# A change to a kernel

A Trainium2 kernel in raw Bass. Each change is traced through the code before it is run; then its result is given, and at the end why.

## The inputs

From the reference program:

~~~python
kernel_name = 'mk_adj_preln_d1_adj_r2_78daf7'
_drawn_inputs = setup_inputs
def setup_inputs(seed: int=0):
    np.random.seed(seed)
    _w = jnp.asarray
    def _rec_inputs():
        import jax
        import jax.numpy as jnp
        _gk = jax.random.key(seed)
        x = -0.0002928 + 1 * jax.random.normal(jax.random.fold_in(_gk, 1), (4096, 256), jnp.float32)
        _a = jax.random.bernoulli(jax.random.fold_in(_gk, 2), 0.000488281, (4096, 4096))
        _a = jnp.logical_or(_a, jnp.swapaxes(_a, -1, -2))
        _a = jnp.logical_or(_a, jnp.eye(4096, dtype=bool))
        adj = _a.astype(jnp.int32)
        return (x, adj)
    x, adj = _rec_inputs()
    def _L0_gnn_setup():
        import jax, jax.numpy as jnp
        import numpy as np
        N_X, N_NEIGH, D_IN, D_HID, D_OUT = (4096, 4096, 256, 32, 128)
        NEG_BIG = -9000000000000000.0
        key = jax.random.key(seed)
        ks = jax.random.split(key, 16)
        s_in = 1.0 / np.sqrt(D_IN)
        s_hid = 1.0 / np.sqrt(D_HID)
        return {'x': jax.random.normal(ks[0], (N_X, D_IN), jnp.float32), 'neigh': jax.random.normal(ks[1], (N_NEIGH, D_IN), jnp.float32), 'adj': jax.random.randint(ks[2], (N_X, N_NEIGH), 0, 2, jnp.int32), 'Wx1': jax.random.uniform(ks[3], (D_IN, D_HID), jnp.float32, -s_in, s_in), 'bx1': jnp.zeros((D_HID,), jnp.float32), 'Wx2': jax.random.uniform(ks[4], (D_HID, D_HID), jnp.float32, -s_hid, s_hid), 'bx2': jnp.zeros((D_HID,), jnp.float32), 'Wn1': jax.random.uniform(ks[5], (D_IN, D_HID), jnp.float32, -s_in, s_in), 'bn1': jnp.zeros((D_HID,), jnp.float32), 'Wn2': jax.random.uniform(ks[6], (D_HID, D_HID), jnp.float32, -s_hid, s_hid), 'bn2': jnp.zeros((D_HID,), jnp.float32), 'Wv': jax.random.uniform(ks[7], (D_IN, D_OUT), jnp.float32, -s_in, s_in), 'bv': jnp.zeros((D_OUT,), jnp.float32), 'Wfx': jax.random.uniform(ks[8], (D_IN, D_OUT), jnp.float32, -s_in, s_in), 'bfx': jnp.zeros((D_OUT,), jnp.float32)}
    _L0_gnn_all = _L0_gnn_setup()
    _L0_gnn_in = {k: v for k, v in _L0_gnn_all.items() if k in ('neigh', 'Wx1', 'bx1', 'Wx2', 'bx2', 'Wn1', 'bn1', 'Wn2', 'bn2', 'Wv', 'bv', 'Wfx', 'bfx')}
    del _L0_gnn_all
    return {'x': x, 'adj': adj, 'L0_gnn_neigh': _L0_gnn_in['neigh'], 'L0_gnn_Wx1': _L0_gnn_in['Wx1'], 'L0_gnn_bx1': _L0_gnn_in['bx1'], 'L0_gnn_Wx2': _L0_gnn_in['Wx2'], 'L0_gnn_bx2': _L0_gnn_in['bx2'], 'L0_gnn_Wn1': _L0_gnn_in['Wn1'], 'L0_gnn_bn1': _L0_gnn_in['bn1'], 'L0_gnn_Wn2': _L0_gnn_in['Wn2'], 'L0_gnn_bn2': _L0_gnn_in['bn2'], 'L0_gnn_Wv': _L0_gnn_in['Wv'], 'L0_gnn_bv': _L0_gnn_in['bv'], 'L0_gnn_Wfx': _L0_gnn_in['Wfx'], 'L0_gnn_bfx': _L0_gnn_in['bfx']}
def setup_inputs(seed=0):
    import zlib
    import numpy as np
    out = dict(_drawn_inputs(seed))
    spreads = {'L0_gnn_bx1': (0.0, 2.0),
     'L0_gnn_bx2': (0.0, 0.585),
     'L0_gnn_bn1': (0.0, 2.0),
     'L0_gnn_bn2': (0.0, 2.0),
     'L0_gnn_bv': (0.0, 0.1),
     'L0_gnn_bfx': (0.0, 0.1)}
    factors = {'L0_gnn_Wx1': 8.0, 'L0_gnn_Wx2': 8.0, 'L0_gnn_Wn1': 8.0, 'L0_gnn_Wn2': 8.0}
    for name, (base, spread) in spreads.items():
        noise = np.random.default_rng([zlib.crc32(name.encode()), seed]).standard_normal(out[name].shape)
        drawn = base * np.exp(spread * noise) if base else spread * noise
        out[name] = jnp.asarray(drawn.astype(out[name].dtype))
    for name, factor in factors.items():
        out[name] = (out[name] * factor).astype(out[name].dtype)
    return out
~~~

## The kernel

This version passes the check below. Parts that the changes do not touch are left out, as marked.

~~~python
from contextlib import ExitStack
import concourse.bass as bass
from concourse import mybir
FP32 = mybir.dt.float32
FP32R = mybir.dt.float32r
BF16 = mybir.dt.bfloat16
INT32 = mybir.dt.int32
ALU = mybir.AluOpType
ACT = mybir.ActivationFunctionType
AX = mybir.AxisListType
P = 128
N_X, N_NEIGH, D_IN, D_HID, D_OUT = 4096, 4096, 256, 32, 128
KT = D_IN // P
BANK = 512
GROUP = BANK
TILES = GROUP // P
GROUPS = N_X // GROUP
NEIGH_GROUPS = N_NEIGH // GROUP
CHUNK = 2 * BANK
CHUNKS = N_NEIGH // CHUNK
STEPS = GROUPS * TILES * CHUNKS
GSTEPS = TILES * CHUNKS
BLOCKS = N_NEIGH // P
# ... lines 24 to 27 left out
LOAD = 2
ADJ_RING = 4
# ... lines 30 to 34 left out
WIDE_IN = 16 * 2
EXP_LAG = CHUNKS + 1
HALF = 2 * CHUNK
HALVES = N_NEIGH // HALF
BACK_LAG = GSTEPS + 3
# ... lines 40 to 45 stand in the diff
X_NORM = (1, 1, 3, 3)
X_TURN = 6
X_FIRST = 8
X_TANH = 11
X_SECOND = 12
X_STACK = 13
# ... lines 52 to 58 stand in the diff
NEWTON_OPS = 2 + 4 * NEWTON
def build(nc, x, adj, neigh, wx1, bx1, wx2, bx2, wn1, bn1, wn2, bn2, wv, bv, wfx, bfx, out):
    with ExitStack() as ctx:
        def sb(name, shape, dt):
            return ctx.enter_context(nc.sbuf_tensor(name, shape, dt))
        def sem(name):
            return ctx.enter_context(nc.semaphore(name))
        scores = sb("scores", [P, 2 * TILES, N_NEIGH], FP32)
        neib = sb("neib", [P, N_NEIGH], FP32R)
        v_hi = sb("v_hi", [P, BLOCKS, D_OUT], FP32R)
        v_lo = sb("v_lo", [P, BLOCKS, D_OUT], FP32R)
        adj_in = sb("adj_in", [P, ADJ_RING, CHUNK], BF16)
# ... lines 71 to 78 left out
        x_rows_t = sb("x_rows_t", [P, KT, GROUP], FP32)
        w_fx = sb("w_fx", [P, KT, D_OUT], FP32)
        b_fx = sb("b_fx", [P, 1, D_OUT], FP32)
# ... lines 82 to 89 stand in the diff
        w1_x = sb("w1_x", [P, KT, D_HID], FP32)
        w2_x = sb("w2_x", [D_HID, P], FP32)
        b1 = sb("b1", [P, 2], FP32)
        b2 = sb("b2", [P, 2], FP32)
# ... lines 94 to 106 left out
        rows = scratch(4, 0, 2, TILES, D_IN)
        hidden = scratch(4, 2048, 2, GROUP)
        w1_n = scratch(4, 3072, KT, P)
        w2_n = scratch(4, 3328, D_HID)
        x_ahead = scratch(5, 3072, TILES, D_IN)
        w_v = scratch(5, 0, KT, D_OUT)
        hidden_stack = pt_hi[:, 0:2, :]
        w2_stack = pt_lo[:, 0, 0:P]
        rows_t = scores[:, 6:8, :].rearrange("p a (g n) -> p (a g) n", n=KT * GROUP)
# ... lines 116 to 123 stand in the diff
        made = sem("made")
        fills = sem("fills")
        turned = sem("turned")
        turned_out = sem("turned_out")
        first_done = sem("first_done")
        hidden_done = sem("hidden_done")
        hidden_hi, hidden_lo = sem("hidden_hi"), sem("hidden_lo")
        w2_hi, w2_done = sem("w2_hi"), sem("w2_done")
        wide_done = sem("wide_done")
        second_done = sem("second_done")
        att_hi, att_out = sem("att_hi"), sem("att_out")
        v_hi_done, v_lo_done = sem("v_hi_done"), sem("v_lo_done")
# ... lines 136 to 138 left out
        x_rows_in, x_ahead_in = sem("x_rows_in"), sem("x_ahead_in")
# ... lines 140 to 142 left out
        x_turned, x_turned_out = sem("x_turned"), sem("x_turned_out")
# ... lines 144 to 146 left out
        adj_ready = [sem(f"adj_ready{i}") for i in range(ADJ_RING // LOAD)]
# ... lines 148 to 151 left out
        leaked = sem("leaked")
        top_done = sem("top_done")
        exp_done = sem("exp_done")
# ... lines 155 to 159 left out
        row_sum_done, sums_done = sem("row_sum_done"), sem("sums_done")
# ... lines 161 to 164 left out
        def wait(engine, semaphore, value):
            if value > 0:
                engine.wait_ge(semaphore, value)
        def x_due(s, stage):
            e = (s - stage) // GSTEPS + 1
            return e if (s - stage) % GSTEPS == 0 and 1 <= e < GROUPS else 0
# ... lines 171 to 183 stand in the diff
        def _(sp):
            x_tiles = x.rearrange("(t p) d -> p t d", p=P)
            neigh_tiles = neigh.rearrange("(t p) d -> p t d", p=P)
            out_tiles = out.rearrange("(t p) d -> p t d", p=P)
            def load_neigh(e):
                par = e % 2
                sp.dma_start(rows[:, par], neigh_tiles[:, bass.ds(e * TILES, TILES), :]).then_inc(rows_in[par], 16)
            def load_x_rows(e):
                sp.dma_start(x_rows[:, :, :], x_tiles[:, bass.ds(e * TILES, TILES), :]).then_inc(x_rows_in, 16)
            def load_x_left(g):
                sp.dma_start(x_left.rearrange("p (t d) -> p t d", d=D_OUT),
                             x_tiles[:, bass.ds(g * TILES, TILES), 0:D_OUT]).then_inc(x_left_in, 16)
# ... lines 196 to 201 stand in the diff
                             wn1[k * P:(k + 1) * P, :].rearrange("p (r h) -> p r h", r=1).to_broadcast(
# ... lines 203 to 233 stand in the diff
                             x_left.rearrange("p (t d) -> p t d", d=D_OUT)).then_inc(left_out, 16)
            def step(s):
# ... lines 236 to 242 stand in the diff
                if e := x_due(s, X_LEFT_LOAD):
                    sp.wait_ge(left_out, 16 * e)
                    load_x_left(e)
                if (s - FIN_LAG - 2) % GSTEPS == 0 and s >= FIN_LAG + 2:
                    g0 = (s - FIN_LAG - 2) // GSTEPS
                    g = g0
                    sp.wait_ge(right_done, g + 1)
                    sp.dma_start(out_tiles[:, bass.ds(g * TILES, TILES), D_OUT:2 * D_OUT],
                                 x_right[:, :, :]).then_inc(right_out, 16)
                    if g0 < GROUPS - 1:
                        sp.wait_ge(right_out, 16 * (g + 1))
                        load_x_right(g + 1)
# ... lines 255 to 262 left out
        def _(pool):
# ... lines 264 to 270 left out
            def left_sum(e, h):
                pool.wait_ge(x_left_in, 16 * (e + 1))
                half = x_left.rearrange("p (t d) -> p t d", d=D_OUT)[:, h * TILES // 2:(h + 1) * TILES // 2]
                pool.tensor_tensor(half, half, b_fx[:, :, :].to_broadcast([P, TILES // 2, D_OUT]), ALU.add).then_inc(
                    x_summed, 1)
            def right_sum(g, h):
                pool.wait_ge(x_right_in, 16 * (g + 1))
                half = x_right[:, h * TILES // 2:(h + 1) * TILES // 2, :]
                pool.tensor_tensor(half, half, b_v[:, :, :].to_broadcast([P, TILES // 2, D_OUT]), ALU.add).then_inc(
                    right_summed, 1)
            def rstd_of(e, i):
# ... lines 282 to 292 left out
                else:
                    done = done + 2 + 4 * (i - 1)
                    pool.wait_ge(newton, done)
                    pool.tensor_tensor(factor[:, :], rstd[:, :], rstd[:, :], ALU.mult).then_inc(newton, 1)
                    pool.wait_ge(newton, done + 1)
                    pool.tensor_tensor(factor[:, :], factor[:, :], var_eps[:, :], ALU.mult).then_inc(newton, 1)
                    pool.wait_ge(newton, done + 2)
                    pool.sem_inc(pool_joined, 1)
                    pool.tensor_scalar(factor[:, :], factor[:, :], -0.5, 1.5, ALU.mult, ALU.add).then_inc(newton, 1)
                    pool.wait_ge(newton, done + 3)
# ... lines 303 to 323 stand in the diff
                    pool.wait_ge(risen, s + 1)
                    half = scores[:, parity * TILES + tile, c * CHUNK + BANK:(c + 1) * CHUNK]
                    pool.tensor_tensor(half, half, mask[:, s % MASK_RING, BANK:CHUNK], ALU.add).then_inc(masked, 1)
# ... lines 327 to 333 stand in the diff
                for i in range(2):
                    if (g := right_due(s - i)) is not None:
                        right_sum(g, i)
                for i in range(NEWTON + 1):
                    if e := x_due(s, X_RSTD[i]):
                        rstd_of(e, i)
            for s in range(END):
# ... lines 341 to 368 stand in the diff
                    wait(act, x_wide, e)
                act.activation(x_rows_t[:, k, :], bank, ACT.Relu).then_inc(x_turned_out, 1)
            def x_tanh(e, bank):
# ... lines 372 to 381 stand in the diff
                    return
                j = 2 * b + u
                act.wait_ge(block_turned, j + 1)
                if b == 0:
                    act.wait_ge(second_done, NEIGH_GROUPS)
                if 2 * b + u >= HI_RING:
                    act.wait_ge(block_used, j - HI_RING + 1)
                act.activation(pt_hi[:, (2 * b + u) % HI_RING], pt[:, u], ACT.Copy).then_inc(hi_done, 1)
            def aggregate(s):
                b = s - COPY_LAG
                if b >= 0 and b % GSTEPS == 0 and b // GSTEPS < GROUPS:
                    g = b // GSTEPS
                    act.wait_ge(block_used, (g + 1) * BLOCKS)
                    wait(act, agg_turned, g)
                    act.wait_ge(x_second, min(GROUPS, g + 3))
                    act.activation(agg[:, :], pa[:, g % 2], ACT.Copy).then_inc(agg_out, 1)
            def rise(s):
                if s >= STEPS:
                    return
                parity, tile, c = chunk_of(s)
                act.wait_ge(scored, s + 1)
                if s == GSTEPS:
                    act.wait_ge(second_done, NEIGH_GROUPS)
                if s == GSTEPS + CHUNKS:
                    act.wait_ge(v_lo_done, NEIGH_GROUPS)
                if tile == 0 and s >= 2 * GSTEPS:
                    act.wait_ge(block_turned, (s // GSTEPS - 2) * BLOCKS + (c + 1) * BLOCKS // CHUNKS)
# ... lines 409 to 443 stand in the diff
                if rows_of_x is x_rows:
                    dve.wait_ge(x_rows_in, 16 * (e + 1))
                else:
                    dve.wait_ge(x_ahead_in, 16)
                wait(dve, aggr_done, e)
                dve.bn_stats(stats[:, i, :], rows_of_x[:, i, :]).then_inc(stats_done, 1)
            def x_aggr(e):
                dve.wait_ge(stats_done, TILES * (e + 1))
                wait(dve, x_normed, TILES * e)
                wait(dve, newton, NEWTON_OPS * e)
                dve.sem_inc(joined, 1)
# ... lines 455 to 492 stand in the diff
                dve.tensor_scalar(x_rows[:, i, :], x_rows[:, i, :], mean_var[:, i, 0:1],
                                  rstd[:, i:i + 1], ALU.subtract, ALU.mult).then_inc(x_normed, 1)
            def x_stack_high(e, par, bank):
                dve.wait_ge(x_second, e + 1)
                wait(dve, scored, GSTEPS * (e - 1))
                dve.tensor_scalar(xs[:, par, :], bank, b2[:, 1:2], None, ALU.add).then_inc(x_att_hi, 1)
            def x_stack_low(e, par, bank):
                dve.wait_ge(x_att_hi, e + 1)
                low = xs[P // 2:P, par, :]
                dve.scalar_tensor_tensor(low, bank[P // 2:P, :], b2[P // 2:P, 1:2], low.bitcast(FP32),
                                         ALU.add, ALU.subtract).then_inc(x_att, 1)
            def x_left_out(e, bank):
                dve.wait_ge(x_summed, 2 * (e + 1))
                dve.wait_ge(x_wide, e + 1)
# ... lines 507 to 513 stand in the diff
            x_aggr(0)
            dve.wait_ge(consts_in[0], CONSTS_IN[0])
            w2_wide = w2_stack.rearrange("p (c h) -> p c h", h=D_HID)
            w2_copies = w2_n.rearrange("p (c h) -> p c h", c=1).to_broadcast([P, P // D_HID, D_HID])
            dve.tensor_copy(w2_wide, w2_copies).then_inc(w2_hi, 1)
            dve.wait_ge(w2_hi, 1)
            for p in (D_HID, 3 * D_HID):
# ... lines 521 to 528 stand in the diff
                dve.wait_ge(adj_ready[n % ADJ_RING // LOAD], 16 * (n // ADJ_RING + 1))
                if n >= MASK_RING:
# ... lines 531 to 533 left out
                dve.tensor_scalar(mask[:, n % MASK_RING, :], adj_in[:, n % ADJ_RING, :], 0.0, MASKED, ALU.is_le,
                                  ALU.mult).then_inc(mask_done, 1)
# ... lines 536 to 547 left out
            def leak(s):
# ... lines 549 to 551 left out
                parity, tile, c = chunk_of(n)
                cols = scores[:, parity * TILES + tile, c * CHUNK:(c + 1) * CHUNK]
                dve.wait_ge(risen, n + 1)
# ... lines 555 to 582 stand in the diff
                        x_stats(e, i)
                    if e := x_due(s, X_NORM[i]):
                        x_normalise(e, i)
                if e := x_due(s, X_AGGR):
                    x_aggr(e)
                if e := x_due(s, X_STACK):
# ... lines 589 to 595 stand in the diff
            def close(s):
                b = s - SUM_LAG
                if b >= 0 and b % GSTEPS == 0 and b // GSTEPS < GROUPS:
                    g = b // GSTEPS
                    parity = g % 2
                    dve.wait_ge(exp_done, (g + 1) * TILES * HALVES)
# ... lines 602 to 609 left out
                if b >= 0 and b % GSTEPS < 2 and b // GSTEPS < GROUPS:
# ... lines 611 to 616 left out
                    for i in range(b % GSTEPS * TILES // 2, (b % GSTEPS + 1) * TILES // 2):
                        last = dve.scalar_tensor_tensor(
                            x_right[:, i, :], pa[:, parity, i * P:(i + 1) * P], inv_sum[:, parity, i:i + 1],
                            x_right[:, i, :], ALU.mult, ALU.add)
                    if b % GSTEPS == 1:
                        last.then_inc(right_done, 1)
            def step(s):
                if s < POOL_MASKS:
# ... lines 625 to 702 stand in the diff
                    last = pe.transpose(bank[:, i * P:(i + 1) * P], x_rows[:, i, k * P:(k + 1) * P], ident[:, :])
                last.then_inc(x_turned, 1)
            def x_first_layer(e, i, bank):
                h, k = i // KT, i % KT
                half = slice(h * BANK // 2, (h + 1) * BANK // 2)
                pe.wait_ge(x_turned_out, KT * (e + 1))
                last = pe.matmul(bank[0:D_HID, half], w1_x[:, k, :], x_rows_t[:, k, half],
                                 start=k == 0, stop=k == KT - 1)
                if i == 2 * KT - 1:
                    last.then_inc(x_first, 1)
# ... lines 713 to 718 left out
            def x_wide_layer(e, tiles, bank):
                pe.wait_ge(x_att, e + 1)
                for i in tiles:
                    for k in range(KT):
                        last = pe.matmul(bank[:, i * D_OUT:(i + 1) * D_OUT], x_rows_t[:, k, i * P:(i + 1) * P],
                                         w_fx[:, k, :], start=k == 0, stop=k == KT - 1)
                if i == TILES - 1:
                    last.then_inc(x_wide, 1)
# ... lines 727 to 736 stand in the diff
                k = s
                parity, tile, c = chunk_of(s)
                if h == 0:
# ... lines 740 to 747 stand in the diff
                on_pool = h == 1 and s >= POOL_MASKS
                if not on_pool:
                    pe.matmul(ps[:, s % 2, half], ident_bf16[:, :], mask[:, s % MASK_RING, half], start=True, stop=False)
                last = pe.matmul(ps[:, s % 2, half], xs[:, parity, tile * P:(tile + 1) * P],
                                 neib[:, c * CHUNK + h * BANK:c * CHUNK + (h + 1) * BANK], start=on_pool, stop=True)
                if h == 1:
                    last.then_inc(scored, 1)
            def turn(s, u):
                b = s - BACK_LAG
                if not 0 <= b < STEPS:
                    return
                parity = b // GSTEPS % 2
                n = 2 * (b % GSTEPS) + u
# ... lines 761 to 770 stand in the diff
                    last = pe.transpose(pt[:, u, i * P:(i + 1) * P],
                                        scores[:, parity * TILES + i, n * P:(n + 1) * P], ident[:, :])
                last.then_inc(block_turned, 1)
            def product(s, u):
                b2_ = 2 * (s - BACK_LAG) + u
                if not 0 <= b2_ < 2 * STEPS:
                    return
                j = b2_
# ... lines 779 to 784 stand in the diff
                    pe.wait_ge(left_done, min(GROUPS, g + 2))
                acc = pa[:, parity, :]
                pe.matmul(acc, v_hi[:, n, :], pt_hi[:, b2_ % HI_RING, :], start=n == 0, stop=False)
                pe.matmul(acc, v_lo[:, n, :], pt_hi[:, b2_ % HI_RING, :], start=False, stop=False)
                pe.matmul(acc, v_hi[:, n, :], pt_lo[:, b2_ % 2, :], start=False, stop=n == BLOCKS - 1).then_inc(
                    block_used, 1)
            def agg_turn(s):
                b = s - FIN_LAG
                if b >= 0 and b % GSTEPS == 0 and b // GSTEPS < GROUPS:
                    g = b // GSTEPS
                    pe.wait_ge(agg_out, g + 1)
                    for i in range(TILES):
# ... lines 797 to 805 stand in the diff
                    if e := x_due(s, X_TURN + i):
                        x_turn(e, i, x_bank(e))
                    if e := x_due(s, X_SECOND + i):
                        x_second_layer(e, i, x_bank(e))
                for i in range(2 * KT):
                    if e := x_due(s, X_FIRST + i):
                        x_first_layer(e, i, x_bank(e))
# ... lines 813 to 832 stand in the diff
    import numpy as np
    import concourse.bacc as bacc
# ... lines 835 to 844 left out
~~~

## The check

Each version is built for the chip and then run in the instruction-level simulator with its race detector on. The run must end, and the outputs must be finite and agree with the reference within bounds. A version can fail by a data race, a semaphore race, a deadlock, NaN or inf, wrong values, a read of memory that it has not written, or a refusal by the build. The simulator fills memory that was never written with NaN and refuses most reads of bytes that still belong to an earlier tile.

## Change 1, to the kernel above

~~~diff
--- before.py
+++ after.py
@@ -40,6 +40,8 @@
 COPY_LAG = BACK_LAG + GSTEPS + 1
 FIN_LAG = COPY_LAG
 SUM_LAG = GSTEPS + EXP_LAG + 1
+FRONT = 3
+FIRST_EXP = GSTEPS - 2
 END = STEPS + FIN_LAG - GSTEPS + 2
 X_LOAD, X_STATS, X_AGGR = -8, -7, -3
 X_RSTD = (-3, -3, -2, -1)
@@ -52,7 +54,7 @@
 X_WIDE, X_LEFT = 15, 18
 X_LEFT_LOAD, X_SUM = 4, 9
 X_RIGHT = 6
-V_START, V_STRIDE = 1, 2
+V_START = 10
 POOL_MASKS = BACK_LAG
 WARM_UP = 12
 NEWTON = 3
@@ -82,8 +84,8 @@
         ident = sb("ident", [P, P], FP32)
         b_v = sb("b_v", [P, 1, D_OUT], FP32)
         ident_bf16 = sb("ident_bf16", [P, P], BF16)
-        top = sb("top", [P, 2, CHUNKS], FP32)
-        neg_top = sb("neg_top", [P, 2, 1], FP32)
+        top = sb("top", [P, TILES, CHUNKS], FP32)
+        neg_top = sb("neg_top", [P, TILES, 1], FP32)
         sums = sb("sums", [P, 2, TILES, HALVES], FP32)
         row_sum = sb("row_sum", [P, TILES], FP32)
         inv_sum = sb("inv_sum", [P, 2, TILES], FP32)
@@ -116,8 +118,8 @@
         ps = ctx.enter_context(nc.psum_tensor("ps_scores", [P, 2, CHUNK], FP32))
         pt = ctx.enter_context(nc.psum_tensor("ps_turned", [P, 2, BANK], FP32))
         pa = ctx.enter_context(nc.psum_tensor("ps_product", [P, 2, BANK], FP32))
-        ps_hidden, ps_value = pa[:, 0, :], pt
-        ps_att = [ps[:, 1, BANK:CHUNK], pa[:, 1, :]]
+        ps_rows, ps_att, ps_hidden = pt[:, 0], pt[:, 1], pa[:, 1, :]
+        ps_value = [pt[:, 0], pa[:, 1, :]]
         consts_in, b2_in = [sem("consts_in_neigh"), sem("consts_in_x")], sem("b2_in")
         wide_in = [sem("wide_in_neigh"), sem("wide_in_x")]
         rows_in = [sem("rows_in0"), sem("rows_in1")]
@@ -171,13 +173,34 @@
         def x_bank(e):
             return pa[:, (e + 1) % 2, :] if e else ps[:, 1, 0:BANK]
         def value_due(s):
-            v = (s - V_START) // V_STRIDE
-            return v if (s - V_START) % V_STRIDE == 0 and 0 <= v < NEIGH_GROUPS else None
+            return s - V_START if 0 <= s - V_START < NEIGH_GROUPS else None
+        def front(neigh_step, step):
+            for e in range(FRONT):
+                neigh_step(e)
+            for s in range(END):
+                step(s)
+                if s % 2 and FRONT + s // 2 <= NEIGH_GROUPS:
+                    neigh_step(FRONT + s // 2)
         def right_due(s):
             b = s - FIN_LAG - X_RIGHT
             return b // GSTEPS + 1 if b >= 0 and b % GSTEPS == 0 and b // GSTEPS < GROUPS - 1 else None
         def chunk_of(s):
+            if s < GSTEPS:
+                return 0, s % TILES, s // TILES
             return s // GSTEPS % 2, s // CHUNKS % TILES, s % CHUNKS
+        def last_chunk(s):
+            return chunk_of(s)[2] == CHUNKS - 1
+        def exp_due(s):
+            i = s - FIRST_EXP
+            if 0 <= i < TILES * HALVES:
+                yield 0, i % TILES, i // TILES
+            e = s - EXP_LAG
+            if GSTEPS <= e < STEPS and e % 2 == 0:
+                yield e // GSTEPS, e // CHUNKS % TILES, e % CHUNKS // 2
+        def exps_of_tile(g, t):
+            return TILES + t + 1 if g == 0 else (g * TILES + t + 1) * HALVES
+        def exps_of_half(g, h):
+            return TILES * (h + 1) if g == 0 else ((g + 1) * TILES - 1) * HALVES + h + 1
         def v_halves(v, half):
             return half[:, v * TILES:(v + 1) * TILES, :].rearrange("p t d -> p (t d)")
         @block.sync
@@ -196,6 +219,7 @@
             def load_x_right(g):
                 sp.dma_start(x_right[:, :, :],
                              x_tiles[:, bass.ds(g * TILES, TILES), D_OUT:2 * D_OUT]).then_inc(x_right_in, 16)
+            load_x_rows(0)
             load_neigh(0)
             for k in range(KT):
                 sp.dma_start(w1_n[:, k].rearrange("p (r h) -> p r h", h=D_HID),
@@ -203,31 +227,34 @@
                                  [P, P // D_HID, D_HID])).then_inc(consts_in[0], 16)
             sp.dma_start(b1[:, 0:1], bn1.rearrange("(r p a) -> r p a", r=1, a=1).to_broadcast(
                 [P // D_HID, D_HID, 1])).then_inc(consts_in[0], 16)
-            load_neigh(1)
-            load_x_rows(0)
             sp.dma_start(w2_n, wn2.rearrange("(r p) h -> r p h", r=1).to_broadcast(
                 [P // D_HID, D_HID, D_HID])).then_inc(consts_in[0], 16)
+            load_neigh(1)
             sp.dma_start(w1_x[:, :, :], wx1.rearrange("(k p) h -> p k h", p=P)).then_inc(consts_in[1], 16)
             sp.dma_start(b1[0:D_HID, 1:2], bx1.rearrange("(p a) -> p a", a=1)).then_inc(consts_in[1], 16)
             sp.dma_start(w2_x.rearrange("p (r h) -> p r h", h=D_HID),
                          wx2.rearrange("p (a h) -> p a h", a=1).to_broadcast([D_HID, P // D_HID, D_HID])).then_inc(
                 consts_in[1], 16)
-            sp.dma_start(x_ahead, x_tiles[:, TILES:2 * TILES, :]).then_inc(x_ahead_in, 16)
             for side, c in enumerate((bn2, bx2)):
                 sp.dma_start(b2[:, side:side + 1],
                              c.rearrange("(r p a) -> r p a", r=1, a=1).to_broadcast([P // D_HID, D_HID, 1])).then_inc(
                     b2_in, 16)
+            def load_wide(side, w, b, w_in, b_in):
+                sp.dma_start(w[:, :, :], w_in.rearrange("(k p) d -> p k d", p=P)).then_inc(wide_in[side], 16)
+                sp.dma_start(b[:, :, :], b_in.rearrange("(a b d) -> a b d", a=1, b=1).to_broadcast([P, 1, D_OUT])
+                             ).then_inc(wide_in[side], 16)
             for e in range(2, NEIGH_GROUPS):
                 sp.wait_ge(turned, KT * (e - 1))
                 load_neigh(e)
-            for side, w, b, w_in, b_in in ((1, w_fx, b_fx, wfx, bfx), (0, w_v, b_v, wv, bv)):
-                sp.dma_start(w[:, :, :], w_in.rearrange("(k p) d -> p k d", p=P)).then_inc(wide_in[side], 16)
-                sp.dma_start(b[:, :, :], b_in.rearrange("(a b d) -> a b d", a=1, b=1).to_broadcast([P, 1, D_OUT])
-                             ).then_inc(wide_in[side], 16)
-            load_x_left(0)
+                if e == 2:
+                    sp.dma_start(x_ahead, x_tiles[:, TILES:2 * TILES, :]).then_inc(x_ahead_in, 16)
+                if e == 3:
+                    load_wide(1, w_fx, b_fx, wfx, bfx)
+                    load_x_left(0)
+                    sp.wait_ge(x_turned, KT)
+                    load_x_rows(1)
+            load_wide(0, w_v, b_v, wv, bv)
             load_x_right(0)
-            sp.wait_ge(x_turned, KT)
-            load_x_rows(1)
             def store_left(e):
                 sp.wait_ge(left_done, e + 1)
                 sp.dma_start(out_tiles[:, bass.ds(e * TILES, TILES), 0:D_OUT],
@@ -236,7 +263,7 @@
                 if e := x_due(s, X_LOAD):
                     sp.wait_ge(x_turned, KT * e)
                     load_x_rows(e)
-                if s == 3:
+                if s == 5:
                     store_left(0)
                 if e := x_due(s, X_LEFT):
                     store_left(e)
@@ -303,21 +330,18 @@
                     pool.tensor_tensor(rstd[:, :], rstd[:, :], factor[:, :], ALU.mult).then_inc(newton, 1)
             for i in range(NEWTON + 1):
                 rstd_of(0, i)
-            def load_adj(n, tile):
-                i, c = n % ADJ_RING, n % CHUNKS
-                pool.dma_start(adj_in[:, i:i + LOAD, :].rearrange("p a n -> p (a n)"),
-                               adj[bass.ds(tile * P, P), c * CHUNK:(c + LOAD) * CHUNK]).then_inc(
-                    adj_ready[i // LOAD], 16)
+            def load_adj(n):
+                i, (_, tile, c) = n % ADJ_RING, chunk_of(n)
+                if n < GSTEPS:
+                    rows_of = adj[tile * P:(tile + LOAD) * P, c * CHUNK:(c + 1) * CHUNK]
+                    pool.dma_start(adj_in[:, i:i + LOAD, :], rows_of.rearrange("(a p) n -> p a n", p=P)).then_inc(
+                        adj_ready[i // LOAD], 16)
+                else:
+                    row = n // CHUNKS * P
+                    pool.dma_start(adj_in[:, i:i + LOAD, :].rearrange("p a n -> p (a n)"),
+                                   adj[row:row + P, c * CHUNK:(c + LOAD) * CHUNK]).then_inc(adj_ready[i // LOAD], 16)
             for n in range(0, ADJ_RING, LOAD):
-                load_adj(n, 0)
-            for i in range(NEWTON + 1):
-                rstd_of(1, i)
-            pool.wait_ge(wide_in[1], WIDE_IN)
-            for h in range(2):
-                left_sum(0, h)
-            pool.wait_ge(wide_in[0], WIDE_IN)
-            for h in range(2):
-                right_sum(0, h)
+                load_adj(n)
             def step(s):
                 if POOL_MASKS <= s < STEPS:
                     parity, tile, c = chunk_of(s)
@@ -327,7 +351,17 @@
                 n = s - LOAD + 2 + ADJ_RING
                 if n % LOAD == 0 and ADJ_RING <= n < STEPS:
                     pool.wait_ge(mask_done, n - ADJ_RING + LOAD)
-                    load_adj(n, n // CHUNKS)
+                    load_adj(n)
+                if s == 0:
+                    for i in range(NEWTON + 1):
+                        rstd_of(1, i)
+                    pool.wait_ge(wide_in[1], WIDE_IN)
+                    for h in range(2):
+                        left_sum(0, h)
+                if s == X_RIGHT:
+                    pool.wait_ge(wide_in[0], WIDE_IN)
+                    for h in range(2):
+                        right_sum(0, h)
                 for i in range(2):
                     if e := x_due(s, X_SUM + i):
                         left_sum(e, i)
@@ -341,28 +375,26 @@
                 step(s)
         @block.scalar
         def _(act):
-            def turned_copy(q):
-                for k in range(KT):
-                    act.wait_ge(turned, KT * q + k + 1)
-                    act.activation(rows_t[:, bass.ds(q, 1), k * GROUP:(k + 1) * GROUP].rearrange("p a n -> p (a n)"),
-                                   pt[:, k], ACT.Copy).then_inc(turned_out, 1)
+            def turned_copy(q, k):
+                act.wait_ge(turned, KT * q + k + 1)
+                act.activation(rows_t[:, q, k * GROUP:(k + 1) * GROUP], ps_rows, ACT.Copy).then_inc(turned_out, 1)
             def neigh_step(e):
-                q = e
-                par = e % 2
-                if e == NEIGH_GROUPS - 2:
-                    x_tanh(0, x_bank(0))
                 if e < NEIGH_GROUPS - 1:
-                    turned_copy(q + 1)
-                act.wait_ge(first_done, q + 1)
-                wait(act, hidden_lo, q - 1)
-                act.activation(hidden[:, par], ps_hidden, ACT.Tanh, bias=b1[:, 0:1]).then_inc(hidden_done, 1)
-                act.wait_ge(hidden_done, q + 1)
-                wait(act, second_done, q - 1)
-                act.activation(hidden_stack[:, par], hidden[:, par], ACT.Copy).then_inc(hidden_hi, 1)
-                if e == 1:
+                    for k in range(KT):
+                        turned_copy(e + 1, k)
+                if e < NEIGH_GROUPS:
+                    act.wait_ge(first_done, e + 1)
+                    wait(act, hidden_lo, e - 1)
+                    act.activation(hidden[:, e % 2], ps_hidden, ACT.Tanh, bias=b1[:, 0:1]).then_inc(hidden_done, 1)
+                    act.wait_ge(hidden_done, e + 1)
+                    wait(act, second_done, e - 1)
+                    act.activation(hidden_stack[:, e % 2], hidden[:, e % 2], ACT.Copy).then_inc(hidden_hi, 1)
+                if e == FRONT - 2:
                     act.wait_ge(consts_in[1], CONSTS_IN[1])
                     for k in range(KT):
                         x_turned_copy(0, k, ps[:, 1 - k, 0:BANK])
+                if e == FRONT - 1:
+                    x_tanh(0, x_bank(0))
             def x_turned_copy(e, k, bank):
                 act.wait_ge(x_turned, KT * e + k + 1)
                 if k == 0:
@@ -372,10 +404,9 @@
                 act.wait_ge(x_first, e + 1)
                 wait(act, agg_turned, e - 2)
                 act.activation(agg[0:D_HID, :], bank[0:D_HID, :], ACT.Tanh, bias=b1[0:D_HID, 1:2]).then_inc(x_hidden, 1)
-            turned_copy(0)
+            for k in range(KT):
+                turned_copy(0, k)
             act.wait_ge(consts_in[0], CONSTS_IN[0])
-            for e in range(NEIGH_GROUPS):
-                neigh_step(e)
             def hi(s, u):
                 b = s - BACK_LAG
                 if not 0 <= b < STEPS:
@@ -409,35 +440,32 @@
                 act.activation(scores[:, parity * TILES + tile, c * CHUNK:(c + 1) * CHUNK], ps[:, s % 2],
                                ACT.Relu, scale=RISE).then_inc(risen, 1)
             def power(s):
-                e = s - EXP_LAG
-                if 0 <= e < STEPS and e % 2 == 0:
-                    parity, tile, c = chunk_of(e)
-                    if c == 0:
-                        act.wait_ge(top_done, e // CHUNKS + 1)
-                        if tile == 0 and e >= 2 * GSTEPS:
-                            act.wait_ge(sums_done, e // GSTEPS - 1)
-                    cols = scores[:, parity * TILES + tile, c * CHUNK:c * CHUNK + HALF]
-                    act.activation(cols, cols, ACT.Exp, bias=neg_top[:, tile % 2, :],
-                                   accum_out=sums[:, parity, tile, c // 2:c // 2 + 1]).then_inc(exp_done, 1)
+                for g, t, h in exp_due(s):
+                    if h == 0:
+                        act.wait_ge(top_done, g * TILES + t + 1)
+                        if t == 0 and g >= 2:
+                            act.wait_ge(sums_done, g - 1)
+                    cols = scores[:, g % 2 * TILES + t, h * HALF:(h + 1) * HALF]
+                    act.activation(cols, cols, ACT.Exp, bias=neg_top[:, t, :],
+                                   accum_out=sums[:, g % 2, t, h:h + 1]).then_inc(exp_done, 1)
             def side(s):
                 if value_due(s - 1) is not None:
                     v = value_due(s - 1)
                     act.wait_ge(wide_done, v + 1)
-                    act.activation(v_halves(v, v_hi), ps_value[:, v % 2], ACT.Copy).then_inc(v_hi_done, 1)
+                    act.activation(v_halves(v, v_hi), ps_value[v % 2], ACT.Copy).then_inc(v_hi_done, 1)
                 for k in range(KT):
                     if e := x_due(s, X_TURN + k):
                         x_turned_copy(e, k, x_bank(e))
                 if e := x_due(s, X_TANH):
                     x_tanh(e, x_bank(e))
             def step(s):
+                aggregate(s)
                 hi(s, 0)
-                aggregate(s)
                 rise(s)
                 hi(s, 1)
                 power(s)
                 side(s)
-            for s in range(END):
-                step(s)
+            front(neigh_step, step)
         @block.vector
         def _(dve):
             def x_stats(e, i, rows_of_x=x_rows):
@@ -455,38 +483,38 @@
                 for i in range(TILES):
                     last = dve.bn_aggr(mean_var[:, i, :], stats[:, i, :])
                 last.then_inc(aggr_done, 1)
-            def att_high(par, q):
+            def att_high(q):
                 dve.wait_ge(second_done, q + 1)
-                dve.tensor_scalar(neib[:, bass.ds(q * GROUP, GROUP)], ps_att[par], b2[:, 0:1], None,
+                dve.tensor_scalar(neib[:, q * GROUP:(q + 1) * GROUP], ps_att, b2[:, 0:1], None,
                                   ALU.add).then_inc(att_hi, 1)
-            def att_low(par, q):
+            def att_low(q):
                 dve.wait_ge(att_hi, q + 1)
                 for p in (D_HID, 3 * D_HID):
-                    part = neib[p:p + D_HID, bass.ds(q * GROUP, GROUP)]
-                    last = dve.scalar_tensor_tensor(part, ps_att[par][p:p + D_HID, :], b2[p:p + D_HID, 0:1],
+                    part = neib[p:p + D_HID, q * GROUP:(q + 1) * GROUP]
+                    last = dve.scalar_tensor_tensor(part, ps_att[p:p + D_HID, :], b2[p:p + D_HID, 0:1],
                                                     part.bitcast(FP32), ALU.add, ALU.subtract)
                 last.then_inc(att_out, 1)
+            def hidden_low(q):
+                dve.wait_ge(hidden_hi, q + 1)
+                low = hidden_stack[P // 2:P, q % 2]
+                dve.tensor_tensor(low, hidden[P // 2:P, q % 2], low.bitcast(FP32), ALU.subtract).then_inc(hidden_lo, 1)
             def neigh_step(e):
-                q = e
-                par = e % 2
                 if e == 1:
                     for i in range(TILES):
                         x_normalise(0, i)
+                if e > 0:
+                    att_high(e - 1)
+                    att_low(e - 1)
+                if e < FRONT:
+                    hidden_low(e)
+                if e == FRONT - 1:
+                    for i in range(TILES):
+                        x_stats(1, i, x_ahead)
                     x_aggr(1)
-                if e == NEIGH_GROUPS - 1:
                     x_stack_high(0, 0, x_bank(0))
                     x_stack_low(0, 0, x_bank(0))
-                if e == NEIGH_GROUPS - 1:
                     for n in range(2):
                         mask_of(n)
-                first = e == 0
-                if not first:
-                    att_high(1 - par, q - 1)
-                dve.wait_ge(hidden_hi, q + 1)
-                low = hidden_stack[P // 2:P, par]
-                dve.tensor_tensor(low, hidden[P // 2:P, par], low.bitcast(FP32), ALU.subtract).then_inc(hidden_lo, 1)
-                if not first:
-                    att_low(1 - par, q - 1)
             def x_normalise(e, i):
                 dve.wait_ge(x_rows_in, 16 * (e + 1))
                 dve.wait_ge(newton, NEWTON_OPS * (e + 1))
@@ -507,7 +535,7 @@
                 dve.tensor_tensor(x_left[:, :], bank, x_left[:, :], ALU.add).then_inc(left_done, 1)
             def value_low(v):
                 dve.wait_ge(v_hi_done, v + 1)
-                dve.tensor_tensor(v_halves(v, v_lo), ps_value[:, v % 2], v_halves(v, v_hi).bitcast(FP32),
+                dve.tensor_tensor(v_halves(v, v_lo), ps_value[v % 2], v_halves(v, v_hi).bitcast(FP32),
                                   ALU.subtract).then_inc(v_lo_done, 1)
             for i in range(TILES):
                 x_stats(0, i)
@@ -521,8 +549,6 @@
                 part = w2_wide[p:p + D_HID]
                 last = dve.tensor_tensor(part, w2_copies[p:p + D_HID], part.bitcast(FP32), ALU.subtract)
             last.then_inc(w2_done, 1)
-            for i in range(TILES):
-                x_stats(1, i, x_ahead)
             dve.wait_ge(b2_in, B2_IN)
             def mask_of(n):
                 k = n
@@ -555,28 +581,28 @@
                 if n >= POOL_MASKS:
                     dve.wait_ge(masked, n + 1 - POOL_MASKS)
                 if c:
-                    dve.wait_ge(leaked, n)
-                start = top[:, tile % 2, c - 1:c] if c else -3.0e38
-                if c == 0 and n >= 2 * CHUNKS:
-                    dve.wait_ge(top_done, n // CHUNKS - 1)
+                    dve.wait_ge(leaked, n if n >= GSTEPS else n + 1 - TILES)
+                start = top[:, tile, c - 1:c] if c else -3.0e38
+                if c == 0 and n >= GSTEPS:
+                    dve.wait_ge(top_done, n // CHUNKS + 1 - TILES)
                 dve.sem_inc(joined, 1)
                 dve.tensor_tensor_reduce(cols, ps[:, n % 2], cols, SLOPE, start, ALU.add, ALU.max,
-                                         top[:, tile % 2, c:c + 1]).then_inc(leaked, 1)
+                                         top[:, tile, c:c + 1]).then_inc(leaked, 1)
             def negate(s):
                 n = s - 1
-                if not 0 <= n < STEPS or n % CHUNKS != CHUNKS - 1:
+                if not 0 <= n < STEPS or not last_chunk(n):
                     return
+                tile = chunk_of(n)[1]
                 dve.wait_ge(leaked, n + 1)
-                if n >= 2 * CHUNKS:
-                    dve.wait_ge(exp_done, (n // CHUNKS - 1) * HALVES)
-                dve.tensor_scalar(neg_top[:, n // CHUNKS % 2, :], top[:, n // CHUNKS % 2, CHUNKS - 1:CHUNKS],
-                                  -1.0, None, ALU.mult).then_inc(top_done, 1)
+                if n >= GSTEPS:
+                    dve.wait_ge(exp_done, exps_of_tile(n // GSTEPS - 1, tile))
+                dve.tensor_scalar(neg_top[:, tile, :], top[:, tile, CHUNKS - 1:CHUNKS], -1.0, None,
+                                  ALU.mult).then_inc(top_done, 1)
             def neigh_rest(s):
+                if s % 2 == 0 and FRONT + s // 2 < NEIGH_GROUPS:
+                    hidden_low(FRONT + s // 2)
                 if value_due(s - 2) is not None:
                     value_low(value_due(s - 2))
-                if s == 1:
-                    att_high(1, NEIGH_GROUPS - 1)
-                    att_low(1, NEIGH_GROUPS - 1)
             def x_work(s):
                 for i in range(TILES):
                     if e := x_due(s, X_STATS + i):
@@ -589,7 +615,7 @@
                     x_stack_high(e, e % 2, x_bank(e))
                 if e := x_due(s, X_STACK + 1):
                     x_stack_low(e, e % 2, x_bank(e))
-                if s == 1:
+                if s == 3:
                     x_left_out(0, pa[:, 0, :])
                 if e := x_due(s, X_LEFT):
                     x_left_out(e, x_bank(e))
@@ -625,78 +651,76 @@
                     mask_of(s + 2)
                 leak(s)
                 lo(s, 0)
+                negate(s)
+                close(s)
+                x_work(s)
                 lo(s, 1)
                 if POOL_MASKS <= s < STEPS - 2:
                     mask_of(s + 2)
                 neigh_rest(s)
-                negate(s)
-                x_work(s)
-                close(s)
-            for e in range(NEIGH_GROUPS):
-                neigh_step(e)
-            for s in range(END):
-                step(s)
+            front(neigh_step, step)
         @block.tensor
         def _(pe):
-            def turn_rows(q, e):
-                par = e % 2
-                pe.wait_ge(rows_in[par], 16 * (e // 2 + 1))
-                for k in range(KT):
-                    wait(pe, turned_out, KT * (q - 1) + k + 1)
-                    for i in range(TILES):
-                        last = pe.transpose(pt[:, k, i * P:(i + 1) * P], rows[:, par, i, k * P:(k + 1) * P],
-                                            ident[:, :])
-                    last.then_inc(turned, 1)
-            def second_layer(par, q):
+            def turn_rows(q, k):
+                if k == 0:
+                    pe.wait_ge(rows_in[q % 2], 16 * (q // 2 + 1))
+                wait(pe, turned_out, KT * q + k)
+                for i in range(TILES):
+                    last = pe.transpose(ps_rows[:, i * P:(i + 1) * P], rows[:, q % 2, i, k * P:(k + 1) * P],
+                                        ident[:, :])
+                last.then_inc(turned, 1)
+            def second_layer(q):
+                if q == 0:
+                    pe.wait_ge(w2_done, 1)
                 pe.wait_ge(hidden_lo, q + 1)
-                wait(pe, att_out, q - 1)
-                pe.matmul(ps_att[par], w2_stack, hidden_stack[:, par], start=True, stop=True).then_inc(second_done, 1)
-            def neigh_step(e):
-                q = e
-                par = e % 2
-                if e == NEIGH_GROUPS - 2:
-                    for i in range(2 * KT):
-                        x_first_layer(0, i, x_bank(0))
-                if e < NEIGH_GROUPS - 1:
-                    turn_rows(q + 1, e + 1)
+                wait(pe, att_out, q)
+                pe.matmul(ps_att, w2_stack, hidden_stack[:, q % 2], start=True, stop=True).then_inc(second_done, 1)
+            def first_layer(q):
                 pe.wait_ge(turned_out, KT * (q + 1))
                 wait(pe, hidden_done, q)
                 for k in range(KT):
-                    last = pe.matmul(ps_hidden, w1_n[:, k, :],
-                                     rows_t[:, bass.ds(q, 1), k * GROUP:(k + 1) * GROUP].rearrange("p a n -> p (a n)"),
+                    last = pe.matmul(ps_hidden, w1_n[:, k, :], rows_t[:, q, k * GROUP:(k + 1) * GROUP],
                                      start=k == 0, stop=k == KT - 1)
                 last.then_inc(first_done, 1)
-                if e == 1:
-                    pe.wait_ge(w2_done, 1)
+            def neigh_step(e):
+                if e < NEIGH_GROUPS - 1:
+                    turn_rows(e + 1, 0)
                 if e > 0:
-                    second_layer(1 - par, q - 1)
-                if e == 1:
+                    second_layer(e - 1)
+                if e < NEIGH_GROUPS - 1:
+                    turn_rows(e + 1, 1)
+                if e < NEIGH_GROUPS:
+                    first_layer(e)
+                if e == FRONT - 2:
                     pe.wait_ge(consts_in[1], CONSTS_IN[1])
                     for k in range(KT):
                         x_turn(0, k, ps[:, 1 - k, 0:BANK])
-                if e == NEIGH_GROUPS - 2:
+                if e == FRONT - 1:
+                    for i in range(2 * KT):
+                        x_first_layer(0, i, x_bank(0))
                     for h in range(2):
                         x_second_layer(0, h, x_bank(0))
-            def value_layer(v, h):
-                if h == 0:
-                    if v == 0:
-                        pe.wait_ge(wide_in[0], WIDE_IN)
-                    if v < 2:
-                        pe.wait_ge(turned_out, KT * NEIGH_GROUPS)
-                    else:
-                        pe.wait_ge(v_lo_done, v - 1)
-                for i in range(h * TILES // 2, (h + 1) * TILES // 2):
+            def value_layer(v):
+                if v == 0:
+                    pe.wait_ge(wide_in[0], WIDE_IN)
+                    pe.wait_ge(turned_out, KT * NEIGH_GROUPS)
+                elif v == 1:
+                    pe.wait_ge(hidden_done, NEIGH_GROUPS)
+                else:
+                    pe.wait_ge(v_lo_done, v - 1)
+                for i in range(TILES):
                     for k in range(KT):
-                        last = pe.matmul(ps_value[:, v % 2, i * D_OUT:(i + 1) * D_OUT],
+                        last = pe.matmul(ps_value[v % 2][:, i * D_OUT:(i + 1) * D_OUT],
                                          rows_t[:, v, k * GROUP + i * P:k * GROUP + (i + 1) * P],
                                          w_v[:, k, :], start=k == 0, stop=k == KT - 1)
-                if h == 1:
-                    last.then_inc(wide_done, 1)
+                last.then_inc(wide_done, 1)
             def x_turn(e, k, bank):
                 if k == 0:
                     wait(pe, left_done, e)
                     pe.wait_ge(x_normed, TILES * (e + 1))
                     wait(pe, right_done, e - 2)
+                    if e == 2:
+                        pe.wait_ge(v_lo_done, NEIGH_GROUPS)
                 elif e:
                     pe.wait_ge(x_turned_out, KT * e + k)
                 for i in range(TILES):
@@ -727,10 +751,9 @@
             pe.wait_ge(made, 2)
             for _ in range(WARM_UP):
                 pe.transpose(pa[:, 1, 0:P], ident[:, :], ident[:, :])
-            turn_rows(0, 0)
+            for k in range(KT):
+                turn_rows(0, k)
             pe.wait_ge(consts_in[0], CONSTS_IN[0])
-            for e in range(NEIGH_GROUPS):
-                neigh_step(e)
             def score(s, h):
                 if s >= STEPS:
                     return
@@ -740,8 +763,8 @@
                     pe.wait_ge(mask_done, k + 1)
                     if s >= 2:
                         pe.wait_ge(leaked, k - 1)
-                    if s < CHUNKS:
-                        pe.wait_ge(att_out, NEIGH_GROUPS - 1 if s == 1 else (s + 1) * CHUNK // GROUP)
+                    if s < GSTEPS and tile == 0:
+                        pe.wait_ge(att_out, (c + 1) * CHUNK // GROUP)
                     if tile == 0 and c == 0:
                         pe.wait_ge(x_att, s // GSTEPS + 1)
                 half = slice(h * BANK, (h + 1) * BANK)
@@ -761,10 +784,9 @@
                 j = 2 * b + u
                 per_half = BLOCKS // HALVES
                 if n % per_half == 0:
-                    pe.wait_ge(exp_done, ((b // GSTEPS + 1) * TILES - 1) * HALVES + n // per_half + 1
-                              )
+                    pe.wait_ge(exp_done, exps_of_half(b // GSTEPS, n // per_half))
                 if b == 0 and u == 0:
-                    pe.wait_ge(v_lo_done, NEIGH_GROUPS)
+                    pe.wait_ge(v_lo_done, NEIGH_GROUPS - 1)
                 if 2 * b + u >= 2:
                     pe.wait_ge(lo_done, j - 1)
                 for i in range(TILES):
@@ -779,6 +801,8 @@
                 n = b2_ % BLOCKS
                 parity = b2_ // BLOCKS % 2
                 pe.wait_ge(lo_done, j + 1)
+                if j < BLOCKS and n % TILES == 0:
+                    pe.wait_ge(v_lo_done, n // TILES + 1)
                 if n == 0:
                     g = b2_ // BLOCKS
                     wait(pe, right_done, g - 1)
@@ -797,9 +821,7 @@
                         last = pe.transpose(pa[:, g % 2, i * P:(i + 1) * P], agg[:, i * P:(i + 1) * P], ident[:, :])
                     last.then_inc(agg_turned, 1)
             def side(s):
-                if s == 0:
-                    second_layer(1, NEIGH_GROUPS - 1)
-                    pe.wait_ge(hidden_done, NEIGH_GROUPS)
+                if s == 1:
                     pe.wait_ge(wide_in[1], WIDE_IN)
                     x_wide_layer(0, range(TILES), pa[:, 0, :])
                 for i in range(2):
@@ -813,20 +835,18 @@
                 for i in range(TILES):
                     if e := x_due(s, X_WIDE + i):
                         x_wide_layer(e, [i], x_bank(e))
-                for h in range(2):
-                    if value_due(s - h) is not None:
-                        value_layer(value_due(s - h), h)
+                if value_due(s) is not None:
+                    value_layer(value_due(s))
             def step(s):
-                turn(s, 0)
                 score(s, 0)
                 score(s, 1)
+                turn(s, 0)
                 product(s, -2)
                 turn(s, 1)
                 product(s, -1)
                 agg_turn(s)
                 side(s)
-            for s in range(END):
-                step(s)
+            front(neigh_step, step)
 INPUTS = ["x", "adj", "L0_gnn_neigh", "L0_gnn_Wx1", "L0_gnn_bx1", "L0_gnn_Wx2", "L0_gnn_bx2", "L0_gnn_Wn1",
           "L0_gnn_bn1", "L0_gnn_Wn2", "L0_gnn_bn2", "L0_gnn_Wv", "L0_gnn_bv", "L0_gnn_Wfx", "L0_gnn_bfx"]
 def kernel(**inputs):
~~~

### Trace

1. The diff, hunk by hunk:
 - Constants: `FRONT = 3`, `FIRST_EXP = GSTEPS - 2` = 14, `V_START = 10`; the stride goes.
 - `top` and `neg_top` grow from 2 to TILES slots.
 - PSUM aliases: `ps_rows` = pt bank 0, `ps_att` = pt bank 1, `ps_hidden` = pa bank 1, `ps_value` = pt bank 0 / pa bank 1.
 - Helpers: `front`, a chunk-major `chunk_of` for s < 16, `exp_due`, `exps_of_tile`, `exps_of_half`.
 - SP: load order changes; `store_left(0)` moves from s == 3 to s == 5.
 - Pool: `load_adj` takes a two-tile form for group 0; the first sums move into steps 0 and 6.
 - ACT, DVE, PE: neighbour steps 3 to 8 interleave with the main steps; the order within steps changes; waits on `att_out`, `leaked`, `exp_done`, `v_lo_done`, `hidden_done` change.

2. Numbers: TILES = 4, CHUNKS = 4, GSTEPS = 16, HALVES = 2, EXP_LAG = 5, BACK_LAG = 19, FIN_LAG = 36. `front` runs neighbour steps 0, 1, 2, then 3 after s=1, 4 after s=3, 5 after s=5, 6 after s=7, 7 after s=9, 8 after s=11. NEIGH_GROUPS = 8, so the last value passes the `<=` test.

3. Does DVE step 0 block on something that needs DVE? `hidden_low(3)` at s=0 waits `hidden_hi` 4, which ACT raises in `neigh_step(3)`, after its step 1. `rise(0)` and `rise(1)` need `scored` 2, and PE needs `mask_done` 2 (masks 0 and 1 are made in DVE's `neigh_step(2)`) and `att_out` 2, made in steps 1 and 2. `leaked` is asked for only by `if s >= 2`. PE then does `first_layer(3)` with `hidden_done` 3. The chain moves.

4. Are the scores fed in time? `pe.wait_ge(att_out, (c + 1) * CHUNK // GROUP)` at s = 0, 4, 8, 12 asks for 2, 4, 6, 8. Group q is finished in neighbour step q+1: group 3 after s=3, group 5 after s=7, group 7 after s=11. Each precedes its reader.

5. Value banks: v = 0 runs at s=10 and waits `turned_out` 16, protecting pt bank 0 from the transposed copies. v = 1 waits `hidden_done` 8, protecting pa bank 1. v ≥ 2 waits `v_lo_done` v-1, which means value v-2 was read by both ACT and DVE. The last value reaches `v_lo` at s=19. The first `turn`, at s=19, needs only pt bank 0 free, last used by v=6, and waits for 7. pt bank 1 was `ps_att`; PE had already waited for `att_out` 8 at s=12. `x_turn` for e=2 in pa bank 1 waits for all eight.

6. Exponentials: group 0 is emitted as half 0 of tiles 0 to 3 at s=14 to 17, half 1 at s=18 to 21. Tile t's second half is number 4+t+1, which matches `exps_of_tile`; half h is complete after 4(h+1), which matches `exps_of_half`. For the top, the previous chunk of the same tile is n-4, and `leaked` n+1-4 counts it. The last chunk of tile 0 is n=12, negated at s=13, before the exponential at 14.

7. DVE now runs `close` ahead of `lo(s, 1)`. At s=36, if the unshown part of `close` waits for `agg_turned`, PE reaches `agg_turn` after `product(36, -1)`, index 33, and `turn(36, 1)`, index 35; both ask for `lo_done` 34, given by `lo(35, 1)`. `aggregate` stands first in the ACT step. No cycle appears there. `x_stack_high` at s=29 waits on PE's step 29, whose `lo_done` needs also end at step 28.

8. SP's main step. Its body after the change, in order: load x rows; `if s == 5: store_left(0)`; `if e := x_due(s, X_LEFT): store_left(e)`; then `if e := x_due(s, X_LEFT_LOAD): sp.wait_ge(left_out, 16 * e); load_x_left(e)`. When does the first `X_LEFT_LOAD` fall? The constant is unchanged context: `X_LEFT_LOAD, X_SUM = 4, 9`. `x_due(4, 4)` gives (4-4)//16 + 1 = 1, the remainder is 0, and 1 <= 1 < 8 holds, so e = 1 at s=4.

9. At s=4, SP executes `sp.wait_ge(left_out, 16)`. Who raises `left_out`? The printed increment is the one in `store_left`, whose DMA is issued by SP itself. At s=4 no store has been issued: `store_left(0)` is now at s=5, and `X_LEFT` = 18 makes the next one at s=18. Before the change the store stood at s=3, one step ahead of the wait. The DMA that would raise the semaphore is thus behind the wait on the same engine's program.

10. Could something else free it? The SP loop itself and lines 255 to 262 are left out, but `X_LOAD = -8` and the step indices imply an ascending s, as on the other engines. A store cannot be issued by another engine, since `store_left` is SP's closure. The Trainium skill says that semaphore waits for a DMA happen on the issuing sequencer before dispatch, so SP stops there and no later DMA is issued.

11. Consequence: `load_x_left(1)` never goes out, so `x_left_in` stays at 16. Pool's `left_sum(1)` at s=9 waits for 32 and stops. Pool then no longer loads adjacency chunks, masks stop arriving, and PE, ACT and DVE run dry soon after. The output stores never come.

12. Remaining places: Pool's first adjacency load per pair covers tiles `tile` and `tile + 1` of one chunk, and n = 0, 2, 4 give tiles 0, 2, 0, matching `chunk_of`. Scratch reuse: `rise(16)` waits `second_done` 8, `rise(20)` waits `v_lo_done` 8, which covers `w_v` in slot 5. The SP prologue waits (`turned` 12 for group 7, from PE's neighbour step 4; `x_turned` 2 from step 1) are met.

13. Ranking: the reordered store against the unchanged wait at s=4 is certain on every schedule, since both stand in one engine's program. Everything else traced closes. The forecast is that the run stalls with SP waiting for `left_out` 16.

Verdict before the run: it deadlocks (chance of passing: 4 in 100).

### Result

The version deadlocked.

~~~text
DeadlockException: Deadlock detected!
simulate(): machine quiescent with 54 timeline(s) still parked — deadlock:
  core 0 I-2381: parked on SemWait { wait: SyncWait { sync_type: semaphore, id: 128, ant_name: Some("x_rows_in"), wait_mode: sem_ge_imm, wait_value: Some(48), wait_reg: None }, receive_overhead_ns: 11 }
  core 0 I-261: parked on SemWait { wait: SyncWait { sync_type: semaphore, id: 130, ant_name: Some("x_left_in"), wait_mode: sem_ge_imm, wait_value: Some(32), wait_reg: None }, receive_overhead_ns: 35 }
  core 0 I-4938: parked on SemWait { wait: SyncWait { sync_type: semaphore, id: 149, ant_name: Some("leaked"), wait_mode: sem_ge_imm, wait_value: Some(10), wait_reg: None }, receive_overhead_ns: 29 }
[cut]
~~~

## Trying a fix

Step 9 found it. `x_left_in` 32 is Pool's `left_sum(1)`; `x_rows_in` 48 is DVE's `x_stats(2, 0)`, fed by SP at s=8; `leaked` 10 is PE's `score(11, 0)`. The rest is cut. Storing at s=4 precedes the wait and keeps the delay.

~~~diff
--- before.py
+++ after.py
@@ -264,5 +264,5 @@
                     sp.wait_ge(x_turned, KT * e)
                     load_x_rows(e)
-                if s == 5:
+                if s == 4:
                     store_left(0)
                 if e := x_due(s, X_LEFT):
~~~

In SP's step 4 `store_left(0)` now stands above `sp.wait_ge(left_out, 16 * e)`, so the store raises `left_out` to 16 and `load_x_left(1)` follows. The store waits for `left_done` 1 from DVE step 3, which needs `x_summed` 2 and `x_wide` 1; neither rests on a later SP load. No count or space changes. The remaining risk is a second fault after s=11, where the stalled run never came: value banks, group 0's exponentials, the new step order. Chance of passing: 82 in 100.

The patched version passed the check.

The pass confirms that the store must be issued before SP's wait for `left_out` 16; the patch cures the fault, and the patched version was not run on a chip. "keeps the delay" is false: in the printed SP step nothing is issued or waited for between a store at s=3 and a store at s=4, and `load_x_left(1)` follows either one, so a store at s=4 takes the same place in SP's program as at s=3. The move past that wait is given up.

## Why change 1 failed

The rule comes from the code: an engine that issues a DMA must issue it before its own wait for a count that cannot be reached without that DMA's increment. The store at s=3 kept this order before the change, one step ahead of the first wait. A chip would hang too: the Trainium skill's DMA page says a semaphore wait happens on the issuing sequencer before dispatch. The chip was not run.

The trace in hindsight. The trace's forecast was right, for the right cause: steps 8 and 9 decided it.

Step 11 is false in how the stall spreads: "Pool then no longer loads adjacency chunks, masks stop arriving, and PE, ACT and DVE run dry soon after". Pool's load at s=6 covers chunks 10 and 11 and at s=8 chunks 12 and 13, so the masks due through DVE's s=9 (up to 11) have their data. DVE stops directly, because SP's load of x rows at s=8 is missing. The step missed that branch.

Step 7 rested on left-out lines: `lo` and part of `close`. Step 10 inferred SP's ascending loop from left-out lines. The patched version's pass shows that the remaining hunks together stall nothing in the simulator.

To carry over. When a step index of a DMA issue is moved, find every wait on the semaphore that DMA raises in the same engine's program, and compute the first step at which each comes due; the issue must come before each such wait whose count cannot be reached without its increment. A wait on another engine stalls in the same way if the issue depends on what follows that wait.
